# Rebalancing the adjacency split to one spread tile in four, with a three-slot PSUM ring for the edge products and half-tile release

A Trainium2 kernel in raw Bass, reviewed for correctness before it was run.

## The reference

~~~python
import numpy as np
import jax
import jax.numpy as jnp
def _softmax(x, axis=-1):
    return jax.nn.softmax(x, axis=axis)
def _gelu(x):
    return jax.nn.gelu(x, approximate=True)
def _silu(x):
    return jax.nn.silu(x)
def _sigmoid(x):
    return jax.nn.sigmoid(x)
def _layernorm(x, axis=-1, eps=1e-05):
    m = jnp.mean(x, axis=axis, keepdims=True)
    v = jnp.var(x, axis=axis, keepdims=True)
    return (x - m) / jnp.sqrt(v + eps)
def _scatter_add(tgt, idx, src, axis=0):
    return tgt.at[idx].add(src)
def _segment_sum(src, seg, n):
    return jax.ops.segment_sum(src, seg, n)
kernel_name = 'mk_adj_resnorm_d1_adj_r2_4d41e1'
def setup_inputs(seed: int=0):
    np.random.seed(seed)
    _w = jnp.asarray
    def _rec_inputs():
        import jax
        import jax.numpy as jnp
        _gk = jax.random.key(seed)
        x = -0.003407 + 1.001 * jax.random.normal(jax.random.fold_in(_gk, 1), (64, 128, 64), jnp.float32)
        _w = (1.0 + jnp.arange(128, dtype=jnp.float32)) ** (-0.5)
        _w = _w / _w.mean()
        _pij = jnp.clip(0.125 * _w[:, None] * _w[None, :], 0.0, 1.0)
        _a = jax.random.uniform(jax.random.fold_in(_gk, 2), (64, 128, 128)) < _pij
        _a = jnp.logical_or(_a, jnp.swapaxes(_a, -1, -2))
        _a = jnp.logical_or(_a, jnp.eye(128, dtype=bool))
        _af = _a.astype(jnp.float32)
        _af = _af * jax.random.uniform(jax.random.fold_in(_gk, 3), (64, 128, 128), jnp.float32, 0.05, 0.999994)
        adj = _af
        return (x, adj)
    x, adj = _rec_inputs()
    def _L0_gnn_setup():
        import jax, jax.numpy as jnp
        import numpy as np
        B, N, F_IN, H = (4, 256, 64, 128)
        key = jax.random.key(seed)
        ks = jax.random.split(key, 14)
        s = lambda fan_in: 1.0 / np.sqrt(fan_in)
        inp = {'x': jax.random.normal(ks[0], (B, N, F_IN), dtype=jnp.float32), 'adj': jax.random.uniform(ks[1], (B, N, N), dtype=jnp.float32), 'skip_conn': 0, 'W_e1': jax.random.uniform(ks[2], (2 * F_IN, H), minval=-s(2 * F_IN), maxval=s(2 * F_IN)), 'b_e1': jax.random.uniform(ks[3], (H,), minval=-s(2 * F_IN), maxval=s(2 * F_IN)), 'W_e2': jax.random.uniform(ks[4], (H, H), minval=-s(H), maxval=s(H)), 'b_e2': jax.random.uniform(ks[5], (H,), minval=-s(H), maxval=s(H)), 'W_n1': jax.random.uniform(ks[6], (H, H), minval=-s(H), maxval=s(H)), 'b_n1': jax.random.uniform(ks[7], (H,), minval=-s(H), maxval=s(H)), 'W_n2': jax.random.uniform(ks[8], (H, H), minval=-s(H), maxval=s(H)), 'b_n2': jax.random.uniform(ks[9], (H,), minval=-s(H), maxval=s(H)), 'W_out': jax.random.uniform(ks[10], (F_IN + H, F_IN), minval=-s(F_IN + H), maxval=s(F_IN + H)), 'b_out': jax.random.uniform(ks[11], (F_IN + H,), minval=-s(F_IN + H), maxval=s(F_IN + H))[:F_IN]}
        return inp
    _L0_gnn_all = _L0_gnn_setup()
    _L0_gnn_in = {k: v for k, v in _L0_gnn_all.items() if k in ('W_e1', 'b_e1', 'W_e2', 'b_e2', 'W_n1', 'b_n1', 'W_n2', 'b_n2', 'W_out', 'b_out')}
    del _L0_gnn_all
    return {'x': x, 'adj': adj, 'L0_gnn_W_e1': _L0_gnn_in['W_e1'], 'L0_gnn_b_e1': _L0_gnn_in['b_e1'], 'L0_gnn_W_e2': _L0_gnn_in['W_e2'], 'L0_gnn_b_e2': _L0_gnn_in['b_e2'], 'L0_gnn_W_n1': _L0_gnn_in['W_n1'], 'L0_gnn_b_n1': _L0_gnn_in['b_n1'], 'L0_gnn_W_n2': _L0_gnn_in['W_n2'], 'L0_gnn_b_n2': _L0_gnn_in['b_n2'], 'L0_gnn_W_out': _L0_gnn_in['W_out'], 'L0_gnn_b_out': _L0_gnn_in['b_out']}
def reference(x, adj, L0_gnn_W_e1, L0_gnn_b_e1, L0_gnn_W_e2, L0_gnn_b_e2, L0_gnn_W_n1, L0_gnn_b_n1, L0_gnn_W_n2, L0_gnn_b_n2, L0_gnn_W_out, L0_gnn_b_out):
    import jax
    import jax.numpy as jnp
    def _L0_gnn_ref(x, adj, skip_conn, W_e1, b_e1, W_e2, b_e2, W_n1, b_n1, W_n2, b_n2, W_out, b_out):
        import jax, jax.numpy as jnp
        import numpy as np
        B, N, F_IN, H = (4, 256, 64, 128)
        n = adj.shape[1]
        innode = jnp.broadcast_to(x[:, None, :, :], (x.shape[0], n, n, x.shape[-1]))
        outnode = jnp.broadcast_to(x[:, :, None, :], (x.shape[0], n, n, x.shape[-1]))
        e_in = jnp.concatenate([innode, outnode], axis=-1)
        node2edge = jax.nn.relu(e_in @ W_e1 + b_e1)
        edge2edge = jax.nn.relu(node2edge @ W_e2 + b_e2)
        out = jnp.einsum('bij,bijh->bjh', adj, edge2edge)
        out = jax.nn.relu(out @ W_n1 + b_n1)
        out = jax.nn.relu(out @ W_n2 + b_n2)
        out = jnp.concatenate([x, out], axis=-1) @ W_out + b_out
        if skip_conn == 1:
            out = out + x
        return out
    x = _layernorm(x + _L0_gnn_ref(x, adj, 0, L0_gnn_W_e1, L0_gnn_b_e1, L0_gnn_W_e2, L0_gnn_b_e2, L0_gnn_W_n1, L0_gnn_b_n1, L0_gnn_W_n2, L0_gnn_b_n2, L0_gnn_W_out, L0_gnn_b_out), axis=-1)
    return x
_drawn_inputs = setup_inputs
def setup_inputs(seed=0):
    import zlib
    import numpy as np
    out = dict(_drawn_inputs(seed))
    spreads = {}
    factors = {'L0_gnn_b_e1': 4.353, 'L0_gnn_b_n1': 8.0, 'L0_gnn_b_n2': 3.846}
    for name, (base, spread) in spreads.items():
        noise = np.random.default_rng([zlib.crc32(name.encode()), seed]).standard_normal(out[name].shape)
        drawn = base * np.exp(spread * noise) if base else spread * noise
        out[name] = jnp.asarray(drawn.astype(out[name].dtype))
    for name, factor in factors.items():
        out[name] = (out[name] * factor).astype(out[name].dtype)
    return out
~~~

## The kernel before

This version passed the check below.

~~~python
from contextlib import ExitStack
import concourse.bass as bass
from concourse import mybir
ALU = mybir.AluOpType
ACT = mybir.ActivationFunctionType
F32 = mybir.dt.float32
BF16 = mybir.dt.bfloat16
TJ = 8
BANK = 512
Y_RING = 4
Y_AHEAD = 2
CHUNKS = 4
PARTS = 3
DMA = 16
LN_EPS = 1e-5
PE_UV, PE_NODE = 1, (2, 3, 4)
ACT_NODE1, ACT_NODE2, ACT_ROOT = 7, 9, 15
DVE_UV = 7
DVE_CUT = (8, 10, 12, 14)
DVE_NORM = (20, 21, 22, 23, 24, 28, 29, 30, 31)
DVE_RELU = {19: 6}
POOL_RESIDUAL = 4
def build_gnn(nc, x, x_t, adj_t, w_e1, b_e1, w_e2, b_e2, w_n1, b_n1, w_n2, b_n2, w_out, b_out, out):
    B, N, F = x.shape
    H = w_e2.shape[0]
    TILES = N // TJ
    PAIRS = TILES // 2
    HALF = BANK // N
    SPREAD = N // 2
    ROWS = SPREAD // 2
    CHUNK = (N - SPREAD) // CHUNKS
    Y_BY_DVE = sorted(DVE_RELU.values())
    assert N == 128 and H == 128 and 2 * F == w_e1.shape[0] and TJ == 2 * HALF
    assert PAIRS % Y_RING == 0 and PAIRS % 4 == 0 and CHUNK % TJ == 0
    with ExitStack() as ctx:
        def sb(name, shape, dt=F32):
            return ctx.enter_context(nc.sbuf_tensor(name, shape, dt))
        def ps(name, shape):
            return ctx.enter_context(nc.psum_tensor(name, shape, F32))
        def sem(name):
            return ctx.enter_context(nc.semaphore(name))
        w_u = sb("w_u", [F, H])
        w_v = sb("w_v", [F, H])
        w_e2_sb = sb("w_e2_sb", [H, H])
        w_n1_sb = sb("w_n1_sb", [H, H])
        w_n2_sb = sb("w_n2_sb", [H, H])
        w_out_x = sb("w_out_x", [F, F])
        w_out_h = sb("w_out_h", [H, F])
        b_uv = sb("b_uv", [H, 2])
        b_e2_sb = sb("b_e2_sb", [H, 1])
        b_n1_sb = sb("b_n1_sb", [H, 1])
        b_n2_sb = sb("b_n2_sb", [H, 1])
        b_out_sb = sb("b_out_sb", [N, F])
        ones = sb("ones", [PARTS, H], BF16)
        x_uv = sb("x_uv", [F, N])
        x_out = sb("x_out", [F, N])
        x_nat = sb("x_nat", [N, F])
        x_bias = sb("x_bias", [N, F])
        uv_next = sb("uv_next", [H, 2, N])
        uv = sb("uv", [H, 2, N])
        y_ring = sb("y_ring", [H, Y_RING, 2 * TJ, N])
        e_ring = sb("e_ring", [H, 2, TJ, N])
        adj_blk = sb("adj_blk", [SPREAD, N])
        adj_rest = sb("adj_rest", [SPREAD, N])
        adj_parts = sb("adj_parts", [SPREAD, PARTS, N], BF16)
        adj_rows = sb("adj_rows", [PARTS, SPREAD * N], BF16)
        adj_wide = sb("adj_wide", [H, N - SPREAD, N])
        agg = sb("agg", [H, N])
        agg_full = sb("agg_full", [H, N])
        node1 = sb("node1", [H, N])
        node2 = sb("node2", [H, N])
        res = sb("res", [N, F])
        y_out = sb("y_out", [N, F])
        dev = sb("dev", [N, F])
        total = sb("total", [N, 1])
        mean = sb("mean", [N, 1])
        squares = sb("squares", [N, 1])
        var4 = sb("var4", [N, 1])
        std2 = sb("std2", [N, 1])
        inv2 = sb("inv2", [N, 1])
        std = sb("std", [N, 1])
        rstd = sb("rstd", [N, 1])
        root_in = sb("root_in", [N, 1])
        zs_ps = ps("zs_ps", [H, TJ * N])
        zc_ps = ps("zc_ps", [H, 2, TJ * N])
        a_ps = ps("a_ps", [H, BANK])
        once_ps = ps("once_ps", [H, BANK])
        node_ps = once_ps[:, 0:N]
        uv_ps = once_ps[:, N:3 * N]
        weights_in = sem("weights_in")
        ones_set = sem("ones_set")
        u_bias_set = sem("u_bias_set")
        root_in_set = sem("root_in_set")
        x_uv_in = sem("x_uv_in")
        x_out_in = sem("x_out_in")
        x_nat_in = sem("x_nat_in")
        adj_in = sem("adj_in")
        cut_step = sem("cut_step")
        rows_in = [sem("rows_in_0"), sem("rows_in_1")]
        low_in = [sem(f"low_in_{q}") for q in range(CHUNKS)]
        wide_in = [sem(f"wide_in_{q}") for q in range(CHUNKS)]
        uv_done = sem("uv_done")
        uv_saved = sem("uv_saved")
        uv_taken = sem("uv_taken")
        y_sum = sem("y_sum")
        y_ready = sem("y_ready")
        y_ready_dve = sem("y_ready_dve")
        z_ready = sem("z_ready")
        e_ready = sem("e_ready")
        a_ready = sem("a_ready")
        spread_agg = sem("spread_agg")
        copied_agg = sem("copied_agg")
        agg_saved = sem("agg_saved")
        node_mm = sem("node_mm")
        node_act = sem("node_act")
        res_bias = sem("res_bias")
        norm_step = sem("norm_step")
        root_done = sem("root_done")
        y_out_free = sem("y_out_free")
        NORM = 9
        ROOT_AT = 5
        WEIGHTS = 12
        def first_node(t):
            return t // 2 * TJ + (SPREAD if t % 2 else 0)
        block = ctx.enter_context(nc.Block())
        def batches(eng, body):
            body(0, first=True)
            with eng.Fori(1, B - 1) as b:
                body(b)
            body(B - 1, last=True)
        @block.sync
        def _(sp):
            sp.dma_start(x_uv[:], x_t[:, 0, :]).then_inc(x_uv_in, DMA)
            sp.dma_start(adj_blk[:], adj_t[0, 0:SPREAD]).then_inc(adj_in, DMA)
            for dst, src in (
                (w_u, w_e1[0:F]), (w_v, w_e1[F:2 * F]), (w_e2_sb, w_e2), (w_n1_sb, w_n1),
                (w_n2_sb, w_n2), (w_out_x, w_out[0:F]), (w_out_h, w_out[F:F + H]),
                (b_uv[:, 0:1], b_e1), (b_e2_sb, b_e2), (b_n1_sb, b_n1), (b_n2_sb, b_n2),
                (b_out_sb, b_out.partition_broadcast(N)),
            ):
                sp.dma_start(dst if isinstance(dst, bass.AP) else dst[:], src).then_inc(weights_in, DMA)
            def rows(b, half):
                sp.wait_ge(cut_step, 4 * b + 4)
                for part in range(PARTS):
                    dst = adj_rows[part:part + 1, half * ROWS * N:(half + 1) * ROWS * N]
                    sp.dma_start(dst.rearrange("p (j i) -> p j i", i=N),
                                 adj_parts[half * ROWS:(half + 1) * ROWS, part, :]
                                 ).then_inc(rows_in[half], DMA)
            def store(b):
                sp.wait_ge(norm_step, NORM * b + NORM)
                sp.dma_start(out[b], y_out[:]).then_inc(y_out_free, DMA)
            def copied(b, q):
                rows_q = slice(q * CHUNK, (q + 1) * CHUNK)
                src = adj_t[b, SPREAD + q * CHUNK:SPREAD + (q + 1) * CHUNK, :].rearrange("j i -> (j i)")
                low = adj_wide[0:H // 2, rows_q, :].rearrange("p j i -> p (j i)")
                high = adj_wide[H // 2:H, rows_q, :].rearrange("p j i -> p (j i)")
                sp.dma_start(low, src.partition_broadcast(H // 2)).then_inc(low_in[q], DMA)
                sp.wait_ge(low_in[q], DMA * (b + 1))
                sp.dma_start(high, low).then_inc(wide_in[q], DMA)
            rows(0, 0)
            rows(0, 1)
            for q in range(CHUNKS):
                copied(0, q)
            def body(b, first=False, last=False):
                def next_copied(b, q):
                    sp.wait_ge(copied_agg, TILES * b + 2 * (q + 1) * CHUNK // TJ)
                    copied(b + 1, q)
                if not last:
                    sp.wait_ge(uv_done, b + 1)
                    sp.dma_start(x_uv[:], x_t[:, b + 1, :]).then_inc(x_uv_in, DMA)
                    sp.wait_ge(cut_step, 4 * b + 4)
                    sp.dma_start(adj_blk[:], adj_t[b + 1, 0:SPREAD]).then_inc(adj_in, DMA)
                if not first:
                    next_copied(b - 1, CHUNKS - 1)
                if not last:
                    next_copied(b, 0)
                    next_copied(b, 1)
                    sp.wait_ge(a_ready, TILES * b + PAIRS)
                    rows(b + 1, 0)
                    next_copied(b, 2)
                if not first:
                    sp.wait_ge(node_mm, 3 * b)
                    sp.wait_ge(res_bias, b)
                sp.dma_start(x_out[:], x_t[:, b, :]).then_inc(x_out_in, DMA)
                sp.dma_start(x_nat[:], x[b]).then_inc(x_nat_in, DMA)
                if not last:
                    sp.wait_ge(a_ready, TILES * b + TILES)
                    rows(b + 1, 1)
                if not first:
                    store(b - 1)
            batches(sp, body)
            store(B - 1)
            sp.wait_ge(y_out_free, DMA * (B + 1))
        @block.gpsimd
        def _(pool):
            nc.gpsimd.memset(ones[:], 1.0).then_inc(ones_set, 1)
            nc.gpsimd.memset(b_uv[:, 1:2], 0.0).then_inc(u_bias_set, 1)
            pool.wait_ge(u_bias_set, 1)
            pool.wait_ge(weights_in, DMA * WEIGHTS)
            def residual(b):
                pool.wait_ge(x_nat_in, DMA * b + DMA)
                pool.wait_ge(agg_saved, b + 1)
                nc.gpsimd.tensor_tensor(x_bias[:], x_nat[:], b_out_sb[:], ALU.add).then_inc(res_bias, 1)
            def body(b, first=False, last=False):
                pool.wait_ge(uv_saved, b + 1)
                if not first:
                    pool.wait_ge(y_sum, PAIRS * b)
                nc.gpsimd.tensor_tensor(uv[:], uv_next[:], b_uv[:].unsqueeze(2).broadcast_to([H, 2, N]),
                                        ALU.add).then_inc(uv_taken, 1)
                pool.wait_ge(uv_taken, b + 1)
                for pair in range(PAIRS):
                    if not (first and pair < Y_RING):
                        pool.wait_ge(z_ready, TILES * b + 2 * (pair - Y_RING + 1))
                    v = uv[:, 0, :].unsqueeze(1).broadcast_to([H, 2 * TJ, N])
                    u = uv[:, 1, :].rearrange("p (s j) -> p s j", s=2)[:, :, pair * TJ:(pair + 1) * TJ]
                    nc.gpsimd.tensor_tensor(y_ring[:, pair % Y_RING].rearrange("p (s j) i -> p s j i", s=2),
                                            v.rearrange("p (s j) i -> p s j i", s=2),
                                            u.unsqueeze(3).broadcast_to([H, 2, TJ, N]),
                                            ALU.add).then_inc(y_sum, 1)
                    if pair == POOL_RESIDUAL and not first:
                        residual(b - 1)
            batches(pool, body)
            residual(B - 1)
        @block.scalar
        def _(act):
            act.wait_ge(root_in_set, 1)
            nc.scalar.activation(root_in[:], root_in[:], ACT.Sqrt)
            act.wait_ge(weights_in, DMA * WEIGHTS)
            def relu_y(b, pair):
                tiles = 1 if pair % PAIRS in Y_BY_DVE else 2
                slot = y_ring[:, pair % Y_RING, 0:tiles * TJ, :]
                act.wait_ge(y_sum, PAIRS * b + pair + 1)
                nc.scalar.activation(slot, slot, ACT.Relu).then_inc(y_ready, 1)
            def relu_e(b, t, first):
                pair = PAIRS * b + t // 2
                act.wait_ge(z_ready, TILES * b + t + 1)
                if t % 2:
                    src = dst = zc_ps[:, t // 2 % 2]
                else:
                    src, dst = zs_ps[:], e_ring[:, t // 2 % 2].rearrange("p j i -> p (j i)")
                    if not (first and t < 4):
                        act.wait_ge(spread_agg, 2 * (pair - 1))
                nc.scalar.activation(dst, src, ACT.Relu, bias=b_e2_sb[:]).then_inc(e_ready, 1)
            def node_relu(b, layer):
                dst, bias = ((node1, b_n1_sb), (node2, b_n2_sb))[layer]
                act.wait_ge(node_mm, 3 * b + layer + 1)
                nc.scalar.activation(dst[:], node_ps, ACT.Relu, bias=bias[:]).then_inc(node_act, 1)
            def root(b):
                act.wait_ge(norm_step, NORM * b + ROOT_AT)
                nc.scalar.activation(std2[:], var4[:], ACT.Sqrt).then_inc(root_done, 1)
            def body(b, first=False, last=False):
                for t in range(TILES):
                    relu_e(b, t, first)
                    pair = t // 2 + Y_AHEAD
                    if t % 2 == 0 and not (last and pair >= PAIRS):
                        relu_y(b, pair)
                    if not first:
                        if t == ACT_NODE1:
                            node_relu(b - 1, 0)
                        if t == ACT_NODE2:
                            node_relu(b - 1, 1)
                        if t == ACT_ROOT:
                            root(b - 1)
            for pair in range(Y_AHEAD):
                relu_y(0, pair)
            batches(act, body)
            node_relu(B - 1, 0)
            node_relu(B - 1, 1)
            root(B - 1)
        @block.vector
        def _(dve):
            nc.vector.memset(root_in[:], 1.0).then_inc(root_in_set, 1)
            nc.vector.memset(y_out[:], 0.0).then_inc(y_out_free, DMA)
            dve.wait_ge(weights_in, DMA * WEIGHTS)
            def cut(b, step, whole=False):
                hi, mid, lo = (adj_parts[:, part, :] for part in range(PARTS))
                if step == 0:
                    dve.wait_ge(adj_in, DMA * b + DMA)
                    if not whole:
                        for half in range(2):
                            dve.wait_ge(rows_in[half], DMA * PARTS * b)
                    ins = nc.vector.tensor_copy(hi, adj_blk[:])
                if step == 1:
                    dve.wait_ge(cut_step, 4 * b + 1)
                    ins = nc.vector.tensor_tensor(adj_rest[:], adj_blk[:], hi, ALU.subtract)
                if step == 2:
                    dve.wait_ge(cut_step, 4 * b + 2)
                    ins = nc.vector.tensor_copy(mid, adj_rest[:])
                if step == 3:
                    dve.wait_ge(cut_step, 4 * b + 3)
                    ins = nc.vector.tensor_tensor(lo, adj_rest[:], mid, ALU.subtract)
                ins.then_inc(cut_step, 1)
            def save_uv(b, first=False):
                dve.wait_ge(uv_done, b + 1)
                if not first:
                    dve.wait_ge(uv_taken, b)
                nc.vector.tensor_copy(uv_next[:].rearrange("p s i -> p (s i)"), uv_ps
                                      ).then_inc(uv_saved, 1)
            def aggregate(b, t, half, first):
                dve.wait_ge(e_ready, TILES * b + t + 1)
                if t == 0 and half == 0 and not first:
                    dve.wait_ge(agg_saved, b)
                pair = PAIRS * b + t // 2
                for k in range(HALF):
                    n = half * HALF + k
                    j = first_node(t) + n
                    if t % 2:
                        if k == 0:
                            q, at = divmod(j - SPREAD, CHUNK)
                            if at == 0:
                                dve.wait_ge(wide_in[q], DMA * (b + 1))
                        e = zc_ps[:, t // 2 % 2, n * N:(n + 1) * N]
                        adj = adj_wide[:, j - SPREAD, :]
                    else:
                        if k == 0:
                            dve.wait_ge(a_ready, 2 * pair + half + 1)
                        e = e_ring[:, t // 2 % 2, n, :]
                        adj = a_ps[:, k * N:(k + 1) * N]
                    ins = nc.vector.tensor_tensor_reduce(e, e, adj, 1.0, 0.0, ALU.mult, ALU.add,
                                                         agg[:, j:j + 1])
                ins.then_inc(copied_agg if t % 2 else spread_agg, 1)
            def save_agg(b, first):
                dve.wait_ge(spread_agg, TILES * (b + 1))
                dve.wait_ge(copied_agg, TILES * (b + 1))
                if not first:
                    dve.wait_ge(node_mm, 3 * b)
                nc.vector.tensor_copy(agg_full[:], agg[:]).then_inc(agg_saved, 1)
            def relu_y(b, pair):
                slot = y_ring[:, pair % Y_RING, TJ:2 * TJ, :]
                dve.wait_ge(y_sum, PAIRS * b + pair + 1)
                nc.vector.tensor_scalar(slot, slot, 0.0, None, ALU.max).then_inc(y_ready_dve, 1)
            def norm(b, step):
                if step == 0:
                    dve.wait_ge(node_mm, 3 * b + 3)
                    dve.wait_ge(res_bias, b + 1)
                    ins = nc.vector.scalar_tensor_tensor(out=res[:], in0=node_ps[:, 0:F], scalar=0.0,
                                                         in1=x_bias[:], op0=ALU.add, op1=ALU.add,
                                                         accum_out=total[:])
                elif step == ROOT_AT:
                    dve.wait_ge(root_done, b + 1)
                else:
                    dve.wait_ge(norm_step, NORM * b + step)
                if step == 1:
                    ins = nc.vector.tensor_scalar(mean[:], total[:], 1.0 / F, None, ALU.mult)
                if step == 2:
                    ins = nc.vector.tensor_scalar(dev[:], res[:], mean[:], None, ALU.subtract)
                if step == 3:
                    ins = nc.vector.scalar_tensor_tensor(out=res[:], in0=dev[:], scalar=1.0, in1=dev[:],
                                                         op0=ALU.mult, op1=ALU.mult, accum_out=squares[:])
                if step == 4:
                    ins = nc.vector.tensor_scalar(var4[:], squares[:], 0.25 / F, 0.25 * LN_EPS, ALU.mult,
                                                  ALU.add)
                if step == 5:
                    ins = nc.vector.reciprocal(inv2[:], std2[:])
                if step == 6:
                    ins = nc.vector.scalar_tensor_tensor(out=std[:], in0=var4[:], scalar=inv2[:],
                                                         in1=std2[:], op0=ALU.mult, op1=ALU.add)
                if step == 7:
                    ins = nc.vector.reciprocal(rstd[:], std[:])
                if step == 8:
                    dve.wait_ge(y_out_free, DMA * (b + 1))
                    ins = nc.vector.tensor_scalar(y_out[:], dev[:], rstd[:], None, ALU.mult)
                ins.then_inc(norm_step, 1)
            def body(b, first=False, last=False):
                for pair in range(PAIRS):
                    for n, (tile, half) in enumerate(((0, 0), (1, 0), (0, 1), (1, 1))):
                        at = 4 * pair + n
                        aggregate(b, 2 * pair + tile, half, first)
                        if at in DVE_RELU:
                            relu_y(b, DVE_RELU[at])
                        if at in DVE_CUT and not last:
                            cut(b + 1, DVE_CUT.index(at))
                        if at == DVE_UV and not last:
                            save_uv(b + 1)
                        if at in DVE_NORM and not first:
                            norm(b - 1, DVE_NORM.index(at))
                save_agg(b, first)
            for step in range(4):
                cut(0, step, whole=True)
            save_uv(0, first=True)
            batches(dve, body)
            for step in range(NORM):
                norm(B - 1, step)
        @block.tensor
        def _(pe):
            pe.wait_ge(weights_in, DMA * WEIGHTS)
            pe.wait_ge(ones_set, 1)
            def uv_products(b):
                pe.wait_ge(x_uv_in, DMA * b + DMA)
                if not (isinstance(b, int) and b == 0):
                    pe.wait_ge(uv_saved, b)
                nc.tensor.matmul(uv_ps[:, 0:N], w_v[:], x_uv[:], start=True, stop=True)
                nc.tensor.matmul(uv_ps[:, N:2 * N], w_u[:], x_uv[:], start=True, stop=True
                                 ).then_inc(uv_done, 1)
            def z_half(b, t, half, first=False):
                if half == 0:
                    pair = PAIRS * b + t // 2
                    if t % 2 == 0:
                        pe.wait_ge(y_ready, pair + 1)
                    elif t // 2 % PAIRS in Y_BY_DVE:
                        pe.wait_ge(y_ready_dve, len(Y_BY_DVE) * b + Y_BY_DVE.index(t // 2) + 1)
                    if t % 2 == 0 and not (first and t < 2):
                        pe.wait_ge(e_ready, TILES * b + t - 1)
                    if t % 2 == 1 and not (first and t < 4):
                        pe.wait_ge(copied_agg, 2 * (pair - 1))
                z = zc_ps[:, t // 2 % 2] if t % 2 else zs_ps[:]
                at = t % 2 * TJ + half * HALF
                y = y_ring[:, t // 2 % Y_RING, at:at + HALF, :].rearrange("p j i -> p (j i)")
                mm = nc.tensor.matmul(z[:, half * BANK:(half + 1) * BANK], w_e2_sb[:], y,
                                      start=True, stop=True)
                if half == 1:
                    mm.then_inc(z_ready, 1)
            def spread(b, pair, half, first):
                if pair % (PAIRS // 2) == 0 and half == 0:
                    pe.wait_ge(rows_in[2 * pair // PAIRS], DMA * PARTS * (b + 1))
                if not (first and pair == 0 and half == 0):
                    pe.wait_ge(spread_agg, 2 * (PAIRS * b + pair) + half)
                at = (pair * TJ + half * HALF) * N
                nc.tensor.matmul(a_ps[:], ones[:], adj_rows[:, at:at + BANK], start=True,
                                 stop=True).then_inc(a_ready, 1)
            def node_product(b, layer, last=False):
                if layer == 0:
                    pe.wait_ge(agg_saved, b + 1)
                    if not last:
                        pe.wait_ge(uv_saved, b + 3)
                    nc.tensor.matmul(node_ps, w_n1_sb[:], agg_full[:], start=True, stop=True
                                     ).then_inc(node_mm, 1)
                if layer == 1:
                    pe.wait_ge(node_act, 2 * b + 1)
                    nc.tensor.matmul(node_ps, w_n2_sb[:], node1[:], start=True, stop=True
                                     ).then_inc(node_mm, 1)
                if layer == 2:
                    pe.wait_ge(node_act, 2 * b + 2)
                    pe.wait_ge(x_out_in, DMA * b + DMA)
                    nc.tensor.matmul(node_ps[:, 0:F], x_out[:], w_out_x[:], start=True, stop=False)
                    nc.tensor.matmul(node_ps[:, 0:F], node2[:], w_out_h[:], start=False, stop=True
                                     ).then_inc(node_mm, 1)
            def body(b, first=False, last=False):
                for pair in range(PAIRS):
                    ahead = not (last and pair == PAIRS - 1)
                    t = 2 * (pair + 1)
                    if ahead:
                        z_half(b, t, 0)
                    spread(b, pair, 0, first)
                    if ahead:
                        z_half(b, t, 1)
                        z_half(b, t + 1, 0, first)
                    spread(b, pair, 1, first)
                    if ahead:
                        z_half(b, t + 1, 1)
                    if pair == PE_UV and not last:
                        if not first:
                            pe.wait_ge(agg_saved, b)
                        uv_products(b + 1)
                    if pair in PE_NODE and not first:
                        node_product(b - 1, PE_NODE.index(pair), last)
            uv_products(0)
            for t in range(2):
                for half in range(2):
                    z_half(0, t, half, first=True)
            batches(pe, body)
            for layer in range(3):
                node_product(B - 1, layer, last=True)
def kernel(x, adj, L0_gnn_W_e1, L0_gnn_b_e1, L0_gnn_W_e2, L0_gnn_b_e2, L0_gnn_W_n1, L0_gnn_b_n1,
           L0_gnn_W_n2, L0_gnn_b_n2, L0_gnn_W_out, L0_gnn_b_out):
    import numpy as np
    import concourse.bacc as bacc
    from concourse.bass_utils import run_bass_kernel_spmd
    def laid(a):
        return np.ascontiguousarray(a)
    def column(a):
        return laid(np.asarray(a).reshape(-1, 1))
    x, adj = np.asarray(x), np.asarray(adj)
    arrays = {
        "x": laid(x),
        "x_t": laid(x.transpose(2, 0, 1)),
        "adj_t": laid(adj.transpose(0, 2, 1)),
        "w_e1": laid(L0_gnn_W_e1), "b_e1": column(L0_gnn_b_e1),
        "w_e2": laid(L0_gnn_W_e2), "b_e2": column(L0_gnn_b_e2),
        "w_n1": laid(L0_gnn_W_n1), "b_n1": column(L0_gnn_b_n1),
        "w_n2": laid(L0_gnn_W_n2), "b_n2": column(L0_gnn_b_n2),
        "w_out": laid(L0_gnn_W_out), "b_out": laid(L0_gnn_b_out),
    }
    nc = bacc.Bacc("TRN2", target_bir_lowering=False, num_devices=1)
    args = [nc.dram_tensor(name, a.shape, mybir.dt.from_np(a.dtype), kind="ExternalInput").ap()
            for name, a in arrays.items()]
    out = nc.dram_tensor("out", x.shape, F32, kind="ExternalOutput").ap()
    build_gnn(nc, *args, out)
    result = run_bass_kernel_spmd(nc, [arrays], core_ids=[0])
    return result.results[0]["out"]
~~~

## The change

The kernel gets each adjacency tile either by a matmul of ones into PSUM ("spread") or by a broadcast DMA into `adj_wide` ("copied"). The change moves from half spread and half copied to one spread tile in every group of four, which takes spread matmuls off the tensor engine and lets more aggregates run on SBUF adjacency. The separate `zs_ps` and `zc_ps` buffers become one three-slot `z_ps`, shared through the `SLOTS` schedule. The tensor engine now refills a copied tile's slot one bank at a time, as soon as the vector engine has finished that half.

~~~diff
--- before.py
+++ after.py
@@ -8,9 +8,10 @@
 TJ = 8
 BANK = 512
 Y_RING = 4
 Y_AHEAD = 2
-CHUNKS = 4
+GROUP = 4
+SLOTS = (0, 1, 0, 2, 1, 0, 1, 2)
 PARTS = 3
 DMA = 16
 LN_EPS = 1e-5
 PE_UV, PE_NODE = 1, (2, 3, 4)
@@ -25,14 +26,17 @@
     H = w_e2.shape[0]
     TILES = N // TJ
     PAIRS = TILES // 2
     HALF = BANK // N
-    SPREAD = N // 2
+    GROUPS = TILES // GROUP
+    S_TILES = GROUPS
+    C_TILES = TILES - S_TILES
+    SPREAD = S_TILES * TJ
     ROWS = SPREAD // 2
-    CHUNK = (N - SPREAD) // CHUNKS
+    CHUNK = (N - SPREAD) // GROUPS
     Y_BY_DVE = sorted(DVE_RELU.values())
     assert N == 128 and H == 128 and 2 * F == w_e1.shape[0] and TJ == 2 * HALF
-    assert PAIRS % Y_RING == 0 and PAIRS % 4 == 0 and CHUNK % TJ == 0
+    assert PAIRS % Y_RING == 0 and S_TILES % 2 == 0 and TILES % len(SLOTS) == 0
     with ExitStack() as ctx:
         def sb(name, shape, dt=F32):
             return ctx.enter_context(nc.sbuf_tensor(name, shape, dt))
         def ps(name, shape):
@@ -80,10 +84,9 @@
         inv2 = sb("inv2", [N, 1])
         std = sb("std", [N, 1])
         rstd = sb("rstd", [N, 1])
         root_in = sb("root_in", [N, 1])
-        zs_ps = ps("zs_ps", [H, TJ * N])
-        zc_ps = ps("zc_ps", [H, 2, TJ * N])
+        z_ps = ps("z_ps", [H, max(SLOTS) + 1, TJ * N])
         a_ps = ps("a_ps", [H, BANK])
         once_ps = ps("once_ps", [H, BANK])
         node_ps = once_ps[:, 0:N]
         uv_ps = once_ps[:, N:3 * N]
@@ -96,10 +99,10 @@
         x_nat_in = sem("x_nat_in")
         adj_in = sem("adj_in")
         cut_step = sem("cut_step")
         rows_in = [sem("rows_in_0"), sem("rows_in_1")]
-        low_in = [sem(f"low_in_{q}") for q in range(CHUNKS)]
-        wide_in = [sem(f"wide_in_{q}") for q in range(CHUNKS)]
+        low_in = [sem(f"low_in_{q}") for q in range(GROUPS)]
+        wide_in = [sem(f"wide_in_{q}") for q in range(GROUPS)]
         uv_done = sem("uv_done")
         uv_saved = sem("uv_saved")
         uv_taken = sem("uv_taken")
         y_sum = sem("y_sum")
@@ -119,10 +122,20 @@
         y_out_free = sem("y_out_free")
         NORM = 9
         ROOT_AT = 5
         WEIGHTS = 12
+        def is_spread(t):
+            return t % GROUP == 0
+        def spread_before(t):
+            return -(-t // GROUP)
+        def copied_before(t):
+            return t - spread_before(t)
         def first_node(t):
-            return t // 2 * TJ + (SPREAD if t % 2 else 0)
+            return TJ * spread_before(t) if is_spread(t) else SPREAD + TJ * copied_before(t)
+        def slot(t):
+            return SLOTS[t % len(SLOTS)]
+        def slot_before(t):
+            return next(u for u in range(t - 1, t - TILES, -1) if slot(u) == slot(t))
         block = ctx.enter_context(nc.Block())
         def batches(eng, body):
             body(0, first=True)
             with eng.Fori(1, B - 1) as b:
@@ -158,34 +171,34 @@
                 sp.wait_ge(low_in[q], DMA * (b + 1))
                 sp.dma_start(high, low).then_inc(wide_in[q], DMA)
             rows(0, 0)
             rows(0, 1)
-            for q in range(CHUNKS):
+            for q in range(GROUPS):
                 copied(0, q)
             def body(b, first=False, last=False):
                 def next_copied(b, q):
-                    sp.wait_ge(copied_agg, TILES * b + 2 * (q + 1) * CHUNK // TJ)
+                    sp.wait_ge(copied_agg, 2 * (C_TILES * b + (q + 1) * CHUNK // TJ))
                     copied(b + 1, q)
                 if not last:
                     sp.wait_ge(uv_done, b + 1)
                     sp.dma_start(x_uv[:], x_t[:, b + 1, :]).then_inc(x_uv_in, DMA)
                     sp.wait_ge(cut_step, 4 * b + 4)
                     sp.dma_start(adj_blk[:], adj_t[b + 1, 0:SPREAD]).then_inc(adj_in, DMA)
                 if not first:
-                    next_copied(b - 1, CHUNKS - 1)
+                    next_copied(b - 1, GROUPS - 1)
                 if not last:
                     next_copied(b, 0)
                     next_copied(b, 1)
-                    sp.wait_ge(a_ready, TILES * b + PAIRS)
+                    sp.wait_ge(a_ready, 2 * S_TILES * b + S_TILES)
                     rows(b + 1, 0)
                     next_copied(b, 2)
                 if not first:
                     sp.wait_ge(node_mm, 3 * b)
                     sp.wait_ge(res_bias, b)
                 sp.dma_start(x_out[:], x_t[:, b, :]).then_inc(x_out_in, DMA)
                 sp.dma_start(x_nat[:], x[b]).then_inc(x_nat_in, DMA)
                 if not last:
-                    sp.wait_ge(a_ready, TILES * b + TILES)
+                    sp.wait_ge(a_ready, 2 * S_TILES * (b + 1))
                     rows(b + 1, 1)
                 if not first:
                     store(b - 1)
             batches(sp, body)
@@ -211,9 +224,10 @@
                 for pair in range(PAIRS):
                     if not (first and pair < Y_RING):
                         pool.wait_ge(z_ready, TILES * b + 2 * (pair - Y_RING + 1))
                     v = uv[:, 0, :].unsqueeze(1).broadcast_to([H, 2 * TJ, N])
-                    u = uv[:, 1, :].rearrange("p (s j) -> p s j", s=2)[:, :, pair * TJ:(pair + 1) * TJ]
+                    g0, g1 = (first_node(2 * pair + n) // TJ for n in range(2))
+                    u = uv[:, 1, :].rearrange("p (g j) -> p g j", j=TJ)[:, g0:g1 + 1:g1 - g0, :]
                     nc.gpsimd.tensor_tensor(y_ring[:, pair % Y_RING].rearrange("p (s j) i -> p s j i", s=2),
                                             v.rearrange("p (s j) i -> p s j i", s=2),
                                             u.unsqueeze(3).broadcast_to([H, 2, TJ, N]),
                                             ALU.add).then_inc(y_sum, 1)
@@ -231,16 +245,15 @@
                 slot = y_ring[:, pair % Y_RING, 0:tiles * TJ, :]
                 act.wait_ge(y_sum, PAIRS * b + pair + 1)
                 nc.scalar.activation(slot, slot, ACT.Relu).then_inc(y_ready, 1)
             def relu_e(b, t, first):
-                pair = PAIRS * b + t // 2
                 act.wait_ge(z_ready, TILES * b + t + 1)
-                if t % 2:
-                    src = dst = zc_ps[:, t // 2 % 2]
-                else:
-                    src, dst = zs_ps[:], e_ring[:, t // 2 % 2].rearrange("p j i -> p (j i)")
-                    if not (first and t < 4):
-                        act.wait_ge(spread_agg, 2 * (pair - 1))
+                src = dst = z_ps[:, slot(t)]
+                if is_spread(t):
+                    s = spread_before(t)
+                    dst = e_ring[:, s % 2].rearrange("p j i -> p (j i)")
+                    if not (first and s < 2):
+                        act.wait_ge(spread_agg, 2 * (S_TILES * b + s - 1))
                 nc.scalar.activation(dst, src, ACT.Relu, bias=b_e2_sb[:]).then_inc(e_ready, 1)
             def node_relu(b, layer):
                 dst, bias = ((node1, b_n1_sb), (node2, b_n2_sb))[layer]
                 act.wait_ge(node_mm, 3 * b + layer + 1)
@@ -299,30 +312,26 @@
             def aggregate(b, t, half, first):
                 dve.wait_ge(e_ready, TILES * b + t + 1)
                 if t == 0 and half == 0 and not first:
                     dve.wait_ge(agg_saved, b)
-                pair = PAIRS * b + t // 2
+                s = spread_before(t)
+                if is_spread(t):
+                    dve.wait_ge(a_ready, 2 * (S_TILES * b + s) + half + 1)
+                elif t % GROUP == 1 and half == 0:
+                    dve.wait_ge(wide_in[t // GROUP], DMA * (b + 1))
                 for k in range(HALF):
                     n = half * HALF + k
                     j = first_node(t) + n
-                    if t % 2:
-                        if k == 0:
-                            q, at = divmod(j - SPREAD, CHUNK)
-                            if at == 0:
-                                dve.wait_ge(wide_in[q], DMA * (b + 1))
-                        e = zc_ps[:, t // 2 % 2, n * N:(n + 1) * N]
-                        adj = adj_wide[:, j - SPREAD, :]
+                    if is_spread(t):
+                        e, adj = e_ring[:, s % 2, n, :], a_ps[:, k * N:(k + 1) * N]
                     else:
-                        if k == 0:
-                            dve.wait_ge(a_ready, 2 * pair + half + 1)
-                        e = e_ring[:, t // 2 % 2, n, :]
-                        adj = a_ps[:, k * N:(k + 1) * N]
+                        e, adj = z_ps[:, slot(t), n * N:(n + 1) * N], adj_wide[:, j - SPREAD, :]
                     ins = nc.vector.tensor_tensor_reduce(e, e, adj, 1.0, 0.0, ALU.mult, ALU.add,
                                                          agg[:, j:j + 1])
-                ins.then_inc(copied_agg if t % 2 else spread_agg, 1)
+                ins.then_inc(spread_agg if is_spread(t) else copied_agg, 1)
             def save_agg(b, first):
-                dve.wait_ge(spread_agg, TILES * (b + 1))
-                dve.wait_ge(copied_agg, TILES * (b + 1))
+                dve.wait_ge(spread_agg, 2 * S_TILES * (b + 1))
+                dve.wait_ge(copied_agg, 2 * C_TILES * (b + 1))
                 if not first:
                     dve.wait_ge(node_mm, 3 * b)
                 nc.vector.tensor_copy(agg_full[:], agg[:]).then_inc(agg_saved, 1)
             def relu_y(b, pair):
@@ -362,9 +371,11 @@
                     ins = nc.vector.tensor_scalar(y_out[:], dev[:], rstd[:], None, ALU.mult)
                 ins.then_inc(norm_step, 1)
             def body(b, first=False, last=False):
                 for pair in range(PAIRS):
-                    for n, (tile, half) in enumerate(((0, 0), (1, 0), (0, 1), (1, 1))):
+                    order = ((0, 0), (1, 0), (0, 1), (1, 1)) if is_spread(2 * pair) else \
+                            ((0, 0), (0, 1), (1, 0), (1, 1))
+                    for n, (tile, half) in enumerate(order):
                         at = 4 * pair + n
                         aggregate(b, 2 * pair + tile, half, first)
                         if at in DVE_RELU:
                             relu_y(b, DVE_RELU[at])
@@ -398,25 +409,27 @@
                     if t % 2 == 0:
                         pe.wait_ge(y_ready, pair + 1)
                     elif t // 2 % PAIRS in Y_BY_DVE:
                         pe.wait_ge(y_ready_dve, len(Y_BY_DVE) * b + Y_BY_DVE.index(t // 2) + 1)
-                    if t % 2 == 0 and not (first and t < 2):
-                        pe.wait_ge(e_ready, TILES * b + t - 1)
-                    if t % 2 == 1 and not (first and t < 4):
-                        pe.wait_ge(copied_agg, 2 * (pair - 1))
-                z = zc_ps[:, t // 2 % 2] if t % 2 else zs_ps[:]
+                user = slot_before(t)
+                if not (first and user < 0):
+                    if not is_spread(user):
+                        pe.wait_ge(copied_agg, 2 * (C_TILES * b + copied_before(user)) + half + 1)
+                    elif half == 0:
+                        pe.wait_ge(e_ready, TILES * b + user + 1)
                 at = t % 2 * TJ + half * HALF
                 y = y_ring[:, t // 2 % Y_RING, at:at + HALF, :].rearrange("p j i -> p (j i)")
-                mm = nc.tensor.matmul(z[:, half * BANK:(half + 1) * BANK], w_e2_sb[:], y,
+                mm = nc.tensor.matmul(z_ps[:, slot(t), half * BANK:(half + 1) * BANK], w_e2_sb[:], y,
                                       start=True, stop=True)
                 if half == 1:
                     mm.then_inc(z_ready, 1)
-            def spread(b, pair, half, first):
-                if pair % (PAIRS // 2) == 0 and half == 0:
-                    pe.wait_ge(rows_in[2 * pair // PAIRS], DMA * PARTS * (b + 1))
-                if not (first and pair == 0 and half == 0):
-                    pe.wait_ge(spread_agg, 2 * (PAIRS * b + pair) + half)
-                at = (pair * TJ + half * HALF) * N
+            def spread(b, t, half, first):
+                s = spread_before(t)
+                if s % (S_TILES // 2) == 0 and half == 0:
+                    pe.wait_ge(rows_in[2 * s // S_TILES], DMA * PARTS * (b + 1))
+                if not (first and s == 0 and half == 0):
+                    pe.wait_ge(spread_agg, 2 * (S_TILES * b + s) + half)
+                at = (s * TJ + half * HALF) * N
                 nc.tensor.matmul(a_ps[:], ones[:], adj_rows[:, at:at + BANK], start=True,
                                  stop=True).then_inc(a_ready, 1)
             def node_product(b, layer, last=False):
                 if layer == 0:
@@ -439,16 +452,18 @@
                 for pair in range(PAIRS):
                     ahead = not (last and pair == PAIRS - 1)
                     t = 2 * (pair + 1)
                     if ahead:
-                        z_half(b, t, 0)
-                    spread(b, pair, 0, first)
+                        z_half(b, t, 0, first)
+                    if is_spread(2 * pair):
+                        spread(b, 2 * pair, 0, first)
                     if ahead:
-                        z_half(b, t, 1)
+                        z_half(b, t, 1, first)
                         z_half(b, t + 1, 0, first)
-                    spread(b, pair, 1, first)
+                    if is_spread(2 * pair):
+                        spread(b, 2 * pair, 1, first)
                     if ahead:
-                        z_half(b, t + 1, 1)
+                        z_half(b, t + 1, 1, first)
                     if pair == PE_UV and not last:
                         if not first:
                             pe.wait_ge(agg_saved, b)
                         uv_products(b + 1)
~~~

## The check

The check is the build for the chip, then a run in the instruction-level simulator with its race detector on. The run must end, and the outputs must be finite and agree with the reference within bounds. The ways it can end:

A. it passes
B. a data race: two accesses to the same memory (SBUF, PSUM or DRAM) that nothing orders, a PSUM bank conflict among them
C. a semaphore race: a wait that different increments can meet, or an increment or clear that is not ordered with a wait and can change what the wait sees
D. deadlock or hang: instructions wait on each other for ever, whether the build finds the cycle, the simulator stops, or the run times out
E. NaN or inf turns up in an output or on the way
F. wrong values: finite, but they differ from the reference by more than the check allows
G. a read of memory that was never written or still holds another tile's data, or an access out of bounds
H. the build refuses the kernel: no space, an operand or instruction that the hardware rules do not allow, or a check of the builder such as low-precision accumulation
I. the chip stops the program with an error

## The review, before the run

The constants become TILES 16, GROUPS 4, S_TILES 4, C_TILES 12, SPREAD 32, ROWS 16 and CHUNK 24.

**z_ps slot reuse (highest risk).** PE writes the slot, ACT applies relu, and DVE reads and rewrites it when the tile is copied. With `SLOTS = (0, 1, 0, 2, 1, 0, 1, 2)`, `slot_before` gives:
- Tiles 0 to 7 follow users -3, -2, 0, -1, 1, 2, 4, 3.
- Tiles 8 to 15 follow users 5, 6, 8, 7, 9, 10, 12, 11.
- Tiles 16 and 17 follow users 13 and 14.

Negative users are copied tiles of the previous batch. `copied_before(-3)` is -3, so the wait is `2*(12b-3)+half+1`. From the previous body, tile 16 uses index 9 and waits for `2*(12b+9)+half+1`, which is the same numbering. Spread users are 0, 4, 8 and 12, and `e_ready >= 16b+user+1` covers ACT's read of both banks.

The half-granular wait needs `copied_agg` to rise half by half in tile order. Even pairs run (0,0),(1,0),(0,1),(1,1) and only tile 1 is copied. Odd pairs run (0,0),(0,1),(1,0),(1,1). Both are in order. Each half is 512 fp32, one bank, so PE refilling half 0 while DVE reads half 1 touches different banks. PSUM use is 6+1+1 banks.

**Deadlock.** PE order was followed against DVE positions:
- `z(4,1)` needs DVE (1,1) at position 3. That sits behind (0,1), which needs `spread(0,1)`, already issued in pair 0.
- `z(5,1)` needs (2,1) at position 5. DVE blocks on `save_uv` only at position 7, and `uv_products` follows `z(5,1)`. The reordered odd pair keeps this acyclic.
- `z(7,1)` needs (3,1), aggregated at position 7 before `save_uv`.
- `z(13,0)` needs `relu_y` at position 19 and (10,0) at position 20. Neither depends on tile 13.
- `z(15,1)` needs (11,1) at position 23, and `spread(12,1)` needs (12,0) at position 24. `root` needs norm step 4 at position 24, and DVE waits for it at position 28.
- `z(3,1)` for b≥1 needs the previous batch's (15,1), which depends on no later PE work.

**a_ps.** The PE wait `2*(S_TILES*b+s)+half` is exactly the number of earlier spread halves. DVE waits for that value plus 1 on `a_ready`. Safe.

**e_ring.** ACT writes slot `s % 2` after `spread_agg >= 2*(4b+s-1)`, which retires s-2. S_TILES is even, so parity holds across batches.

**adj_wide.** Chunk q holds copied tiles 3q to 3q+2, which are t = 4q+1 to 4q+3. DVE waits on `wide_in[t // GROUP]` at `t % GROUP == 1`, the first of them. SP reloads after `copied_agg >= 2*(12b+3(q+1))`. Chunk 3 is still reloaded at the start of the next body, before tile 13 needs it.

**adj_rows.** Half 0 feeds s = 0 and 1 and is replaced after `a_ready >= 8b+4`. Half 1 is replaced after `8(b+1)`. PE waits on `rows_in` at s = 0 and s = 2. The cut's waits still precede any new rows transfer.

**agg.** `save_agg` waits for 8(b+1) and 24(b+1), matching 4×2 and 12×2 increments. Columns 0-31 and 32-127 are each written once.

**y_ring.** The group pairs are (0,4),(5,6),(1,7),(8,9),(2,10),(11,12),(3,13),(14,15). They match `first_node` and cover all 16 groups. Each stepped slice has two elements and ends within 16. Reuse through `z_ready` is unchanged.

**Scope and space.** The local `slot` in each `relu_y` does not hide the `slot(t)` used by `relu_e` and `aggregate`. `adj_wide` grows to 48 KiB per partition, for a total near 110 KiB, well inside SBUF.

**Numerics.** Copied adjacency is fp32. The spread path keeps its three bf16 parts. The arithmetic per node is the same.

Least trusted: the slice `g0:g1 + 1:g1 - g0`, the one new access-pattern form, followed by the half-granular `copied_agg` wait. Numpy-like indexing and the counts above close both.

A 0.89, B 0.03, C 0.01, D 0.02, E 0.005, F 0.02, G 0.005, H 0.015, I 0.005.

Forecast: A.

## The result

The version passed the check.

## Why

The pass rests on several orderings that can be counted from the code. No variant with a part left out is shown, so every broken version described here is not run.

**z_ps, copied user.** PE refills one bank of a slot after `pe.wait_ge(copied_agg, 2 * (C_TILES * b + copied_before(user)) + half + 1)`. This is right only if `copied_agg` counts finished halves in tile order. In pairs 0, 2, 4 and 6 the even tile is spread and raises `spread_agg`, so only the odd tile counts. In pairs 1, 3, 5 and 7 both tiles are copied, and `((0, 0), (0, 1), (1, 0), (1, 1))` puts their halves in order.

Take tile 5 at b = 0. Its user is tile 2, and half 1 waits for 2·1+2 = 4. The increments are (1,0), (1,1), (2,0), (2,1), so the fourth is the right one. With the old order kept in pair 1, the fourth would be (3,0). PE could then write the bank of (2,1) while DVE still had to read it, with nothing ordering the two (not run).

**z_ps, spread user.** Tiles 2, 6, 10 and 14 follow tiles 0, 4, 8 and 12. The wait `e_ready, TILES * b + user + 1` at half 0 is enough. One activation reads both banks into `e_ring`, and PE issues half 1 after half 0.

**Batch edge.** Tile 3 has user -1, and `copied_before(-1)` is -1. Its waits are 24b-1 and 24b, the last two halves of the batch before. The test `first and user < 0` skips them only where no such batch exists.

**a_ps.** One bank serves every spread half. `2 * (S_TILES * b + s) + half` makes PE wait for all earlier spread halves. DVE waits for one more `a_ready` than that.

**adj_wide.** Chunk q is tiles 4q+1 to 4q+3. DVE waits for `wide_in[t // GROUP]` at `t % GROUP == 1`, before its first read. SP reloads after 2·(12b+3(q+1)), the end of tile 4q+3.

**Node order.** The slice `g0:g1 + 1:g1 - g0` gives groups (0,4), (5,6), (1,7), (8,9), (2,10), (11,12), (3,13), (14,15), the groups of `first_node`. A slip here could put values in wrong `agg` columns: finite, but wrong (not run).

**Progress.** In pair 1, PE has z(4), z(5) and then `uv_products`. DVE has (2,1) at position 5 and `save_uv` after position 7. PE's z(5,1) waits for position 5, which precedes the DVE wait on `uv_done`, so there is no cycle. In pair 6, PE has `spread(12,1)` and then z(15,1). DVE has (12,0) at position 24, and its wait for `root_done` comes after position 28. ACT's `root` follows `relu_e` of tile 15. PE's latest need is position 24, so this chain ends too.

**Totals.** `save_agg` waits for 8(b+1) and 24(b+1). These match 4 spread and 12 copied tiles of two halves each. PSUM is 6+1+1 banks, as before.

The evidence does not settle whether the new split is faster, how close the outputs come to the bounds, or whether any wait could be loosened.

## On a chip

No chip run is shown. The Trainium skill's page on PSUM says that two engines in one bank and quadrant at once raise an error; the half-tile release keeps PE and DVE in different banks by the code's waits, and the simulator's check, which counts PSUM bank conflicts, passed; no run on a chip is shown to confirm it. The gain in time is likewise not shown.

## The review in hindsight

The forecast was right. The deciding step was to list every `slot_before` user and then check that "`copied_agg` … rise[s] half by half in tile order", pair by pair, instead of accepting the threshold as written. The batch edge was counted too, by matching user -3 with tile 13 of the previous body.

One reason is misplaced. In the deadlock part, "The reordered odd pair keeps this acyclic" credits the new order with progress. With the old order, (2,1) would sit at position 6, still before `save_uv` at position 7, so no cycle would arise there. What the new order protects is the meaning of the count: under the old one, z(5,1) would be released by (3,0). The review had stated the need for tile order under slot reuse, so the result is unaffected.

The slice was ranked as the place of least trust. Its eight pairs had already been listed, so what was left open was whether the builder takes the stepped form, and the pass settles that. The half-granular wait, which depends on a loop order in another engine's block, stood second there, though the review had marked slot reuse "highest risk".

## What to carry to other kernels

When a release goes from whole tiles to parts counted on one semaphore, write out the order in which the increments occur and check that the n-th one is the part the waiter means; a change of loop order on the producing engine can change that meaning. When a ring follows an irregular schedule, list the previous user of every slot, including across the loop's edge, and check that each kind of user has its own release. Before releasing a PSUM tile by half to another engine, check as well that the halves do not share a bank and quadrant, because the Trainium skill's page on PSUM makes bank and quadrant the unit to guard.
